# A change to a kernel

A Trainium2 kernel in raw Bass. Each change is traced through the code before it is run; then its result is given, and at the end why.

## The inputs

From the reference program:

~~~python
kernel_name = 'mk_xattn_ffn_d1_seqx_r4_282c24'
~~~

The reference program's inputs, by name, type and shape:

~~~text
x: float32 [32, 256, 256]
ctx_1024: float32 [32, 120, 256]
L0_xattn_Wq: float32 [256, 256]
L0_xattn_Wk: float32 [256, 256]
L0_xattn_Wv: float32 [256, 256]
L0_xattn_Wp: float32 [256, 256]
L0_xattn_bp: float32 [256]
L0_ffn_norm_weight: float32 [256]
L0_ffn_router_weight: float32 [16, 256]
L0_ffn_router_bias: float32 [16]
L0_ffn_fc1_weight: float32 [16, 1024, 256]
L0_ffn_fc1_bias: float32 [16, 1024]
L0_ffn_fc2_weight: float32 [16, 256, 1024]
L0_ffn_fc2_bias: float32 [16, 256]
~~~

## The kernel

This version passes the check below. Parts that the changes do not touch are left out, as marked.

~~~python
import concourse.bass as bass
from concourse import mybir
from contextlib import ExitStack
FP32 = mybir.dt.float32
FP32R = mybir.dt.float32r
BF16 = mybir.dt.bfloat16
FP16 = mybir.dt.float16
I32 = mybir.dt.int32
U32 = mybir.dt.uint32
ALU = mybir.AluOpType
ACT = mybir.ActivationFunctionType
AX = mybir.AxisListType
P = 128
B, S, D = 32, 256, 256
M = 120
H, DH = 16, 16
KD = D // P
TB = S // P
N = B * S
NT = N // P
E = 16
F = 1024
KF = F // P
CAP = N // E
NC = 8
CT = N // NC
TC = NT // NC
GT = CAP // P
# ... lines 29 to 39 left out
FE = 2
def attention_phase(nc, ctx, sem, bank, ident, L, search_consts, x, ctxT, wq, wk, wv, wp, bp, nw, rw, rb, out, xn_table):
    def sb(name, shape, dt):
        return ctx.enter_context(nc.sbuf_tensor(name, shape, dt))
# ... lines 44 to 94 left out
    pool_const, dve_const, search_const = sem("pool_const"), sem("dve_const"), sem("search_const")
# ... lines 96 to 117 left out
    def known(b):
        return isinstance(b, int)
    def batch(i, c, off):
        b, j = 2 * i + c - off, i + (c - off) // 2
        return b, (c - off) % 2, j, not known(b) or 0 <= b < B
    def run(eng, step, first, last):
        lo = last + 2 + (last + 2) % 2
        hi = (B + first) // 2 * 2
# ... lines 126 to 130 left out
        for s in range(hi, B + last):
# ... lines 132 to 134 left out
    def _(sp):
        def load_x(b, u):
            sp.dma_start(X[u][:, :, :], x[bass.ds(b, 1), :, :].rearrange("o (t p) d -> p (o t) d", p=P)) \
                .then_inc(x_loaded[u], 16)
        def load_ctx(b, u):
            sp.dma_start(CTX[u][:, :, :], ctxT[bass.ds(b, 1), :, :].rearrange("o (k p) m -> p (o k) m", p=P)) \
# ... lines 141 to 143 left out
        for t, w, loaded in ((wk_sb, wk, wk_loaded), (wq_sb, wq, w_loaded), (wv_sb, wv, w_loaded), (wp_sb, wp, w_loaded)):
            sp.dma_start(t[:, :, :], w.rearrange("(k p) c -> p k c", p=P)).then_inc(loaded, 16)
        sp.dma_start(bp_sb[:, :], bp.rearrange("(o d) -> o d", o=1).to_broadcast([P, D])).then_inc(w_loaded, 16)
        load_x(1, 1)
        load_ctx(1, 1)
        sp.dma_start(nw_sb[:, :], nw).then_inc(w_loaded, 16)
        sp.dma_start(rw_sb[:, :, :], rw.rearrange("(k p) e -> p k e", p=P)).then_inc(w_loaded, 16)
        sp.dma_start(rb_sb[:, :], rb.rearrange("(o d) -> o d", o=1).to_broadcast([P, E])).then_inc(w_loaded, 16)
        sp.wait_ge(pool_const, NCONST)
        sp.wait_ge(dve_const, 6)
        for u in range(2):
            sp.dma_start(KX[u][MAX_ROW:P:HP, :, :, :, :].bitcast(FP32).rearrange("p n f e m -> p (n f e m)"), ones[:, :]) \
                .then_inc(ones_moved, 16)
        def hold(s, value):
            wait(sp, s, value)
            if not known(value):
                sp.sem_inc(sp_passed, 1)
        def step(i, c):
            def attended():
                b, u, j, live = batch(i, c, 0)
                if live:
# ... lines 165 to 167 left out
                    sp.dma_start(OC[:, :, :].rearrange("p g q -> p (g q)"), PVS[0:P:2, :, :]).then_inc(oc_moved, 16)
            def row_sums():
                b, u, j, live = batch(i, c, 0)
                if live:
# ... lines 172 to 174 left out
                    sp.dma_start(RC[:, :, :].rearrange("p g q -> p (g q)"), PVS[1:P:2, :, :]).then_inc(rc_moved, 16)
            def maxima():
                b, u, j, live = batch(i, c, -1)
                if live:
                    hold(nmT_ready, b + 1)
                    sp.dma_start(QX[u][MAX_ROW:P:HP, :, :].bitcast(FP32), NMT[:, :].bitcast(FP32)).then_inc(max_moved[u], 16)
            def clear_maxima():
                b, u, j, live = batch(i, c, -2)
                if live:
                    hold(score_done, HN * (b - 1))
                    if known(b) and b < 2:
                        hold(dve_const, 6)
                    sp.dma_start(QX[u][MAX_ROW:P:HP, :, :].bitcast(FP32), no_max[:, :]).then_inc(qx_moved[u], 16)
            def queries(term, part, ready):
                b, u, j, live = batch(i, c, -2)
                if live:
                    hold(ready, b + 1)
                    hold(score_done, HN * (b - 1))
                    sp.dma_start(QX[u][term:P:4, :, :].bitcast(FP32).rearrange("p (n e) q -> p n (e q)", e=HE),
                                 part[:, :, :].bitcast(FP32).rearrange("p e q -> p (e q)")).then_inc(qx_moved[u], 16)
            def keys(term, part, ready):
                b, u, j, live = batch(i, c, -2)
                if live:
                    hold(ready, b + 1)
                    hold(score_done, HN * (b - 1))
                    sp.dma_start(KX[u][term:P:4, :, :, :, :].bitcast(FP32).rearrange("p n f e m -> p n (f e m)"),
                                 part[:, :, :, :].bitcast(FP32).rearrange("p f e m -> p (f e m)")).then_inc(kx_moved[u], 16)
            def rows():
                b, u, j, live = batch(i, c, -3)
                if live and not (known(b) and b < 2):
# ... lines 205 to 207 left out
            def context():
                b, u, j, live = batch(i, c, -3)
                if live and not (known(b) and b < 2):
# ... lines 211 to 213 left out
            def store_x1():
                b, u, j, live = batch(i, c, 2)
                if live:
                    hold(x1_ready, b + 1)
                    sp.dma_start(out[bass.ds(b, 1), :, :].rearrange("o (t p) d -> p (o t) d", p=P),
                                 X1[u][:, :, :]).then_inc(x1_stored[u], 16)
            def store_xn2():
                b, u, j, live = batch(i, c, 4)
                if live:
                    hold(xn2_ready, b + 1)
                    sp.dma_start(xn_table.rearrange("(p t) d -> p t d", t=NT)[:, bass.ds(TB * b, TB), :],
# ... lines 225 to 234 left out
            rows()
# ... lines 236 to 239 left out
        run(sp, step, -3, 4)
        for u in range(2):
            sp.wait_ge(x1_stored[u], 16 * (B // 2))
            sp.wait_ge(xn2_stored[u], 16 * (B // 2))
    @block.gpsimd
    def _(pool):
# ... lines 246 to 255 left out
        def step(i, c):
# ... lines 257 to 264 left out
            def normalise(src, mv, rstd, dst, ready):
                pool.sem_inc(pool_passed, 1)
                for t in range(TB):
                    ins = pool.tensor_scalar(dst[:, t, :], src[:, t, :], mv[:, t, 0:1], rstd[:, t:t + 1],
# ... lines 269 to 283 left out
            def rows2():
                b, u, j, live = batch(i, c, 2)
                if live:
                    wait(pool, xn2T_done, b - 1)
                    wait(pool, xn2_stored[u], 16 * j)
                    pool.wait_ge(rstd2_ready, b + 1)
                    normalise(X1[u], mv2[u], rstd2[u], XN2[u], xn2_ready)
            def residual():
                b, u, j, live = batch(i, c, -1)
                if live:
                    if known(b) and b == 0:
                        pool.wait_ge(w_loaded, 16 * 7)
                    wait(pool, x1_ready, b - 1)
                    pool.tensor_tensor(XB[u][:, :, :], X[u][:, :, :],
                                       bp_sb[:, :].rearrange("p (o d) -> p o d", o=1).to_broadcast([P, TB, D]),
                                       ALU.add).then_inc(xb_ready, 1)
            deviations(-2, mv1, ve1, rstd1, 1.0, EPS, stats1_ready, ve1_ready, rstd1_ready)
            rows1()
# ... lines 302 to 310 stand in the diff
        act.activation(warm[:, :], minus_half[:, 0:1], ACT.Exp)
        def step(i, c):
            def exp(k):
                b, u, j, live = batch(i, c, 0)
                if live:
                    act.wait_ge(score_done, HN * b + k // 2 + 1)
                    wait(act, pv_done, HN * (b - 2) + k // 2 + 1)
                    act.activation(PT[u][0:M, HE * k:HE * (k + 1), :], score_bank[k % 2][0:M, :], ACT.Exp, scale=SCALE) \
                        .then_inc(exp_ready, 1)
            def keep_pv(half, ready):
                b, u, j, live = batch(i, c, 0)
                if live:
                    act.wait_ge(pv_done, HN * b + 2 * (half + 1))
                    wait(act, oc_moved, 16 * b)
                    wait(act, rc_moved, 16 * b)
                    act.activation(PVS[:, half, :], pv_bank[half][:, :], ACT.Copy).then_inc(ready, 1)
            def rows():
                b, u, j, live = batch(i, c, -2)
# ... lines 329 to 354 left out
            def keys():
                b, u, j, live = batch(i, c, -2)
                if live:
# ... lines 358 to 361 left out
                    if known(b) and b == 0:
# ... lines 363 to 366 left out
            def rows2():
                b, u, j, live = batch(i, c, 3)
                if live:
                    act.wait_ge(xn2T_done, b + 1)
                    wait(act, logit_done, b - 1)
                    if known(b) and b == 0:
# ... lines 373 to 387 left out
            rows2()
            keep_pv(1, pvs1_ready)
            rows()
# ... lines 391 to 394 left out
    def _(dve):
# ... lines 396 to 400 left out
        def step(i, c):
# ... lines 402 to 425 left out
            def rows():
# ... lines 427 to 480 left out
            rows()
# ... lines 482 to 484 left out
    def _(pe):
        pe.wait_ge(pool_const, 2)
        pe.wait_ge(wk_loaded, 16)
        def step(i, c):
            def transpose_rows(dst, src, done):
                for k in range(KD):
                    for t in range(TB):
                        ins = pe.transpose(dst[:, k * S + t * P:k * S + (t + 1) * P], src[:, t, k * P:(k + 1) * P],
                                           ident[:, :])
                ins.then_inc(done, 1)
            def keys():
                b, u, j, live = batch(i, c, -3)
                if live:
                    pe.wait_ge(ctx_loaded[u], 16 * (j + 1))
                    if known(b) and b < 3:
# ... lines 500 to 507 left out
            def rows():
                b, u, j, live = batch(i, c, -2)
                if live:
                    pe.wait_ge(xn_ready, b + 1)
                    if known(b) and b < 2:
                        wait(pe, xnT_ready, b)
                    elif known(b) and b < 6:
# ... lines 515 to 518 left out
            def queries():
                b, u, j, live = batch(i, c, -2)
                if live:
                    if known(b) and b == 0:
                        pe.wait_ge(w_loaded, 16 * 7)
                    pe.wait_ge(xnT_ready, b + 1)
                    if known(b) and b < 5:
# ... lines 526 to 533 left out
            def values():
                b, u, j, live = batch(i, c, -2)
                if live:
                    pe.wait_ge(ctx_loaded[u], 16 * (j + 1))
                    if known(b) and b < 2:
                        wait(pe, va_ready, b)
                    elif known(b) and b == 2:
# ... lines 541 to 546 left out
            def max_scores(q):
                b, u, j, live = batch(i, c, -1)
                if live:
                    t, n = q // HN, q % HN
                    if q == 0:
                        if known(b) and b == 0:
# ... lines 553 to 560 left out
            def maxima():
                b, u, j, live = batch(i, c, -1)
                if live:
                    pe.wait_ge(max_ready, NQ * (b + 1))
                    if known(b) and b + 1 >= B:
# ... lines 566 to 583 left out
            def weigh(k, off):
                b, u, j, live = batch(i, c, off)
                if live:
                    if k == 0:
                        if known(b) and b + 1 >= B:
# ... lines 589 to 592 left out
                    if k == 2:
                        if known(b) and b + 2 >= B:
# ... lines 595 to 603 left out
            def project():
                b, u, j, live = batch(i, c, 1)
                if live:
                    pe.wait_ge(oT_ready, b + 1)
                    if known(b) and b + 1 >= B:
# ... lines 609 to 616 left out
            def rows2():
                b, u, j, live = batch(i, c, 3)
                if live:
                    pe.wait_ge(xn2_ready, b + 1)
                    if known(b) and b + 4 >= B:
                        pe.wait_ge(ql_ready, B)
# ... lines 623 to 626 left out
            def router_logits():
                b, u, j, live = batch(i, c, 3)
                if live:
                    pe.wait_ge(xn2T_ready, b + 1)
                    if known(b) and b + 4 >= B:
                        pe.wait_ge(nmT_ready, B)
# ... lines 633 to 640 left out
            rows2()
# ... lines 642 to 651 left out
            rows()
# ... lines 653 to 665 left out
def search_constants(pool, consts, same_e, same_e_below, same_e16, zero_row):
    pool.memset(same_e[:, :], 0.0).then_inc(consts, 1)
    pool.memset(zero_row[:, :], 0.0).then_inc(consts, 1)
    n = 2
    for k in range(-(NC - 1), NC):
        pool.wait_ge(consts, n)
        pool.affine_select(out=same_e[:, :], in_=same_e[:, :], compare_op=ALU.not_equal, fill=1.0, base=k * E,
                           pattern=[[-1, P]], channel_multiplier=1).then_inc(consts, 1)
        n += 1
    pool.wait_ge(consts, n)
    pool.affine_select(out=same_e_below[:, :], in_=same_e[:, :], compare_op=ALU.is_gt, fill=0.0, base=0,
                       pattern=[[1, P]], channel_multiplier=-1).then_inc(consts, 1)
    pool.tensor_copy(same_e16[:, :], same_e[:, :]).then_inc(consts, 1)
def sum_experts(eng, tree, src, ready):
    for k, dst in enumerate(tree):
# ... lines 681 to 683 left out
        eng.tensor_tensor(dst[:, :, :], src[:, :, 0:w], src[:, :, w:2 * w], ALU.add).then_inc(ready, 1)
        src = dst
def routed_phase(nc, ctx, sem, bank, ident, L, search_consts, slot_table, first_ranks, xn_table, w1T, b1, w2T, b2, nw, out):
    def sb(name, shape, dt):
        return ctx.enter_context(nc.sbuf_tensor(name, shape, dt))
    def pair(name, shape, dt):
        return [sb(f"{name}{u}", shape, dt) for u in range(2)]
    same_e, same_e_below, same_e16, zero_row = search_consts
    probs = sb("probs", [P, NT, E], FP32)
    W1, W2 = sb("W1", [P, KD, F], FP32), sb("W2", [P, KF, D], FP32)
# ... lines 694 to 696 left out
    XG = pair("XG", [P, GT, D], FP32)
# ... lines 698 to 700 left out
    ones16 = sb("ones16", [P, P], FP16)
    spread = sb("spread", [P, E, NC, TC], FP16)
# ... lines 703 to 705 left out
    row_f, row_of = sb("row_f", [P, E, GT], FP32), sb("row_of", [P, E + 2, GT], I32)
    rows2 = sb("rows2", [P, 2, GT, 2 * P], FP32)
    RI = pair("RI", [P, GT], I32)
    FR, first_place = pair("FR", [P, GT, P], FP32), pair("first_place", [P, GT], FP32)
    before = sb("before", [P, GT, P], FP16)
# ... lines 711 to 717 left out
    B2 = pair("B2", [P, D], FP32)
    II, IO = pair("II", [P, GT], I32), pair("IO", [P, GT], I32)
    GK = pair("GK", [P, GT], FP32)
    XTH, XTL = pair("XTH", [P, KD, CAP], FP32R), pair("XTL", [P, KD, CAP], FP32R)
    hf4 = sb("hf4", [P, 4, CAP], FP32)
    HH, HL = pair("HH", [P, KF, CAP], FP32R), pair("HL", [P, KF, CAP], FP32R)
    Y0 = sb("Y0", [P, GT, D], FP32)
    C = pair("C", [P, GT, D], FP32)
    ranked2 = sb("ranked2", [P, 2, CT], FP32)
    cand, missed, both = (sb(n, [P, 1], U32) for n in ("cand", "missed", "both"))
    bit = [sb(f"bit{u}", [P, 1], U32) for u in range(2)]
    missed_i, cand_i = (sb(n, [P, 1], I32) for n in ("missed_i", "cand_i"))
    count16 = sb("count16", [P, 1], FP16)
    counts = sb("counts", [P, 2], FP32)
    need = sb("need", [P, 8], FP32)
    warm_gelu = sb("warm_gelu", [P, 1], FP32)
    HF = [hf4[:, n, :] for n in range(4)]
    RK = [rows2[:, u, :, :] for u in range(2)]
    picked = [picked2[:, u, :, :] for u in range(2)]
    prefix, chosen = ranked2[:, 0, :], ranked2[:, 1, :]
    first_rows = [ranked2[:, u, :].rearrange("p (r w) -> p r w", w=2 * P) for u in range(2)]
    table_rows = rows2[:, :, :, :].rearrange("p u r w -> p (u r w)").rearrange("p (j s q) -> p j s q", s=2, q=P)
    W1_1 = HH[1][:, :, :].rearrange("p f (s k c) -> p s k f c", s=2, k=KD)
    mx, rsm = gate_total, no_gate
    LT = hf4[:, 0:2, :].rearrange("p n s -> p (n s)")
    junk = hf4[:, 2:4, :].rearrange("p n s -> p (n s)")
    LP = junk.rearrange("p (j q) -> p j q", j=TC)
    eq = Y0[:, :, :].rearrange("p g d -> p (g d)")
    gt = picked2[:, :, :, :].rearrange("p u r q -> p (u r q)")
    eq_count, gt_count = (C[u][:, :, :].rearrange("p g d -> p (g d)") for u in range(2))
    taken, gates = eq_count.rearrange("p (t e) -> p t e", e=E), gt_count.rearrange("p (j q) -> p j q", j=TC)
    expl = rows2[:, 0, :, :].rearrange("p r w -> p (r w)").rearrange("p (t e) -> p t e", e=E)
    tree_at = rows2[:, 1, :, :].rearrange("p r w -> p (r w)")
    tree, start = [], 0
    for k in range(4):
        w = NT * (E >> (k + 1))
        tree.append(tree_at[:, start:start + w].rearrange("p (t e) -> p t e", t=NT))
        start += w
    xt_bank = bank[0:2]
    h_bank = bank[2:6]
    y_bank = bank[6:8]
    last_bank = [bank[0], bank[1], bank[6], bank[7]]
    logits_t, cnt_bank, first_ends_bank = bank[0:2], bank[2], bank[3]
    ends_bank, taken_bank, gates_bank = bank[4:6], bank[6:8], bank[6:8]
    lp_ready, lt_done = sem("lp_ready"), sem("lt_done")
    step_dve, bit_ready = sem("step_dve"), sem("bit_ready")
    count_ready, total_done = sem("count_ready"), sem("total_done")
# ... lines 765 to 771 stand in the diff
    gathered = [sem(f"gathered{u}") for u in range(2)]
    first_ranked = [sem(f"first_ranked{u}") for u in range(2)]
    first_gated = [sem(f"first_gated{u}") for u in range(2)]
    ranked = [sem(f"ranked{u}") for u in range(2)]
    rank_consts, spread_ready, ends_done, ends_ready = (sem(n) for n in ("rank_consts", "spread_ready", "ends_done", "ends_ready"))
    below_ready, tile_ready, row_ready = sem("below_ready"), sem("tile_ready"), sem("row_ready")
    ri_ready, place_ready, idx_ready = sem("ri_ready"), sem("place_ready"), sem("idx_ready")
    gate_picked, gate_found = sem("gate_picked"), sem("gate_found")
    taken_done, gate_step, gates_ready = sem("taken_done"), sem("gate_step"), sem("gates_ready")
    gates_t_done, table_ready = sem("gates_t_done"), sem("table_ready")
    xt_done, xth_ready, xt_ready = sem("xt_done"), sem("xth_ready"), sem("xt_ready")
    h_done, hf_ready, hh_ready, hl_ready = sem("h_done"), sem("hf_ready"), sem("hh_ready"), sem("hl_ready")
    y_done, y0_ready, c_ready = sem("y_done"), sem("y0_ready"), sem("c_ready")
    added, gk_ready = sem("added"), sem("gk_ready")
    last_done, last_ready, last_c = sem("last_done"), sem("last_ready"), sem("last_c")
    pool_passed, dve_passed = sem("pool_passed_e"), sem("dve_passed_e")
    block = ctx.enter_context(nc.Block())
    @block.sync
    def _(sp):
        def load_1(e):
            sp.wait_ge(w1l_ready, 2 * e)
            sp.dma_start(W1[:, :, :], w1T[bass.ds(e, 1), :, :].rearrange("o (k p) f -> p (o k) f", p=P)) \
                .then_inc(w1_loaded, 16)
        def load_2(e):
            sp.wait_ge(w2l_ready, e)
            sp.dma_start(W2[:, :, :], w2T[bass.ds(e, 1), :, :].rearrange("o (k p) d -> p (o k) d", p=P)) \
                .then_inc(w2_loaded, 16)
        def load_b(e, u, first=False):
            if not first:
                sp.wait_ge(y0_ready, e)
            sp.dma_start(B2[u][:, :], b2[bass.ds(e, 1), :].to_broadcast([P, D])).then_inc(b2_loaded[u], 16)
        sp.dma_start(W1[:, :, :], w1T[0:1, :, :].rearrange("o (k p) f -> p (o k) f", p=P)).then_inc(w1_loaded, 16)
        sp.dma_start(W2[:, :, :], w2T[0:1, :, :].rearrange("o (k p) d -> p (o k) d", p=P)).then_inc(w2_loaded, 16)
        sp.dma_start(NW[:, :], nw).then_inc(c_loaded, 16)
        sp.dma_start(B1[:, :], b1).then_inc(c_loaded, 16)
        load_b(0, 0, True)
        load_b(1, 1, True)
        load_1(1)
        load_2(1)
        load_1(2)
        sp.wait_ge(prefix_ready, 1)
        for e in range(FE):
# ... lines 814 to 821 stand in the diff
        load_2(3)
        load_b(3, 1)
        with sp.Fori(2, E // 2) as i:
            for u in range(2):
                load_1(2 * i + u)
                load_2(2 * i + u)
# ... lines 828 to 835 stand in the diff
            e = 2 * i + u
            pool.wait_ge(ri_ready, e - 1)
            pool.sem_inc(pool_passed, 1)
            lookup(RK[u], slot_table, RI[u], ranked[u])
        def gather(i, u):
            e = 2 * i + u
            pool.wait_ge(idx_ready, e + 1)
            pool.wait_ge(xt_done, e - 1)
            pool.sem_inc(pool_passed, 1)
            lookup(XG[u], xn_table, II[u], gathered[u])
        def add_up(i, u, first):
            e = 2 * i + u
            pool.wait_ge(c_ready, e + 1)
            if not first:
                pool.wait_ge(added, 16 * GT * e)
            pool.sem_inc(pool_passed, 1)
            for g in range(GT):
                pool.indirect_dma_start(out=out, in_=C[u][:, g, :], in_offset=None, compute_op=ALU.add,
# ... lines 854 to 858 left out
                  allow_small_or_imprecise_dtypes=True).then_inc(rank_consts, 1)
        pool.iota(p_row[:, :], pattern=[[1, P]], base=0, channel_multiplier=0,
                  allow_small_or_imprecise_dtypes=True).then_inc(rank_consts, 1)
        pool.memset(row_of[:, E:E + 2, :], 0).then_inc(rank_consts, 1)
        pool.memset(ones16[:, :], 1.0).then_inc(rank_consts, 1)
        pool.wait_ge(mx_ready, 1)
        pool.tensor_tensor(expl, L[:, :, :], mx[:, :, :].to_broadcast([P, NT, E]), ALU.subtract).then_inc(lx_ready, 1)
        pool.wait_ge(ex_ready, 1)
        sum_experts(pool, tree, expl, sum_ready)
        pool.wait_ge(w1h_ready, 2)
        pool.tensor_tensor(W1L[:, :, :], W1[:, :, :], W1H[:, :, :].bitcast(FP32), ALU.subtract).then_inc(w1l_ready, 2)
        pool.wait_ge(w2h_ready, 1)
        pool.tensor_tensor(W2L[:, :, :], W2[:, :, :], W2H[:, :, :].bitcast(FP32), ALU.subtract).then_inc(w2l_ready, 1)
        pool.wait_ge(w1h_ready, 4)
        for k in range(KD):
            pool.tensor_tensor(W1_1[:, 1, k, :, :], W1[:, k, :].rearrange("p (f c) -> p f c", c=P),
                               W1_1[:, 0, k, :, :].bitcast(FP32), ALU.subtract).then_inc(w1l_ready, 1)
        pool.wait_ge(rsm_ready, 1)
# ... lines 877 to 893 stand in the diff
        add_up(0, 0, True)
        gather(2, 0)
        ranks(3, 0)
        add_up(0, 1, False)
        gather(2, 1)
        with pool.Fori(2, E // 2 - 2) as i:
            ranks(i + 1, 1)
            add_up(i - 1, 0, False)
            gather(i + 1, 0)
            ranks(i + 2, 0)
            add_up(i - 1, 1, False)
            gather(i + 1, 1)
        ranks(E // 2 - 1, 1)
        add_up(E // 2 - 3, 0, False)
        gather(E // 2 - 1, 0)
        add_up(E // 2 - 3, 1, False)
        gather(E // 2 - 1, 1)
        add_up(E // 2 - 2, 0, False)
        add_up(E // 2 - 2, 1, False)
        add_up(E // 2 - 1, 0, False)
        for g in range(GT):
            pool.wait_ge(last_c, g + 1)
            if g == 0:
                pool.wait_ge(added, 16 * GT * (E - 1))
            pool.indirect_dma_start(out=out, in_=C[1][:, g, :], in_offset=None, compute_op=ALU.add,
                                    out_offset=bass.IndirectOffsetOnAxis(ap=IO[1][:, g:g + 1], axis=0)).then_inc(added, 16)
        pool.wait_ge(added, 16 * GT * E)
    @block.vector
    def _(dve):
        n = [0]
        def then(ins):
            n[0] += 1
            ins.then_inc(step_dve, 1)
            dve.wait_ge(step_dve, n[0])
        def decide(turn, r):
            m = 3 * ROUNDS * turn + (base + 3 * r)
            dve.tensor_scalar(junk, LT, cand[:, :].bitcast(FP32), None, ALU.is_ge, ALU.add,
                              accum_out=count16[:, :]).then_inc(count_ready, 1)
# ... lines 932 to 943 stand in the diff
        dve.tensor_reduce(mx[:, :, 0], L[:, :, :], axis=AX.X, op=ALU.max).then_inc(mx_ready, 1)
        dve.wait_ge(lt_done, 1)
        for j in range(2):
            ins = dve.tensor_copy(LT[:, 512 * j:512 * (j + 1)], logits_t[j][:, :])
        then(ins)
        dve.tensor_scalar(junk, LT, 0.0, None, ALU.is_ge, ALU.add, accum_out=count16[:, :]).then_inc(count_ready, 1)
        dve.memset(bit[0][:, :], 1 << 30).then_inc(bit_ready, 1)
        dve.wait_ge(total_done, 1)
        then(dve.tensor_scalar(missed_i[:, :], cnt_bank[:, 0:1], GMAX, None, ALU.is_lt))
        then(dve.tensor_scalar(cand_i[:, :], missed_i[:, :], 31, 31, ALU.logical_shift_left, ALU.arith_shift_right))
        dve.wait_ge(bit_ready, 1)
        then(dve.tensor_scalar(cand[:, :], cand_i[:, :].bitcast(U32), bit[0][:, :], None, ALU.bitwise_xor))
        base = n[0]
        for r in range(31 % ROUNDS):
            decide(0, r)
        with dve.Fori(0, 31 // ROUNDS) as turn:
            for r in range(31 % ROUNDS, 31 % ROUNDS + ROUNDS):
                decide(turn, r)
# ... lines 962 to 964 left out
        thr = cand[:, :].bitcast(FP32)
        dve.tensor_scalar(gt, LT, thr, None, ALU.is_gt, ALU.add, accum_out=counts[:, 0:1]).then_inc(step_dve, 1)
        dve.tensor_scalar(eq, LT, thr, None, ALU.is_equal, ALU.add, accum_out=counts[:, 1:2]).then_inc(step_dve, 1)
        n[0] += 2
        dve.wait_ge(step_dve, n[0])
# ... lines 970 to 978 left out
        def spread_of(lo, hi):
            dve.tensor_tensor(spread[:, lo:hi, :, :],
                              ident[:, :].rearrange("p (c e o) -> p e c o", e=E, o=1)[:, lo:hi, :, :].to_broadcast([P, hi - lo, NC, TC]),
                              prefix[:, P - 1:CT:P].rearrange("p (a b j) -> p a b j", a=1, b=1).to_broadcast([P, hi - lo, NC, TC]),
# ... lines 983 to 985 left out
        def tiles(g):
# ... lines 987 to 998 left out
            dve.tensor_copy(row_of[:, lo:hi, :], row_f[:, lo:hi, :]).then_inc(row_ready, 1)
        def gate_values():
            dve.wait_ge(taken_done, 1)
            dve.wait_ge(probs_ready, 1)
# ... lines 1003 to 1016 left out
            dve.tensor_tensor(gates.rearrange("p j (c e) -> p c j e", e=E), probs[:, :, :].rearrange("p (c j) e -> p c j e", j=TC),
                              gate_scale[:, :, :].rearrange("p (c j) o -> p c j o", j=TC).to_broadcast([P, NC, TC, E]),
                              ALU.mult).then_inc(gates_ready, 1)
        def next_rows(e, u):
            dve.tensor_copy(RI[u][:, :], row_of[:, bass.ds(e + 2, 1), :].rearrange("p o r -> p (o r)")).then_inc(ri_ready, 1)
        def numbers(e, u, at):
            tile = tile_of[:, bass.ds(e, 1), :].rearrange("p o r -> p (o r)")
            dve.scalar_tensor_tensor(II[u][:, :], at[u][:, :], float(NT), tile, ALU.mult, ALU.add)
            dve.scalar_tensor_tensor(out_row[:, bass.ds(e, 1), :].rearrange("p o r -> p (o r)"), tile, float(P), at[u][:, :],
                                     ALU.mult, ALU.add).then_inc(idx_ready, 1)
# ... lines 1027 to 1039 left out
        def find_first(u):
            dve.wait_ge(first_ranked[u], 16 * GT)
            count(u, FR, first_place, range(GT))
            dve.wait_ge(place_ready, u + 1)
            numbers(u, u, first_place)
# ... lines 1045 to 1047 left out
        def find(i, u, r):
# ... lines 1049 to 1052 left out
            if r == GT - 1:
                dve.wait_ge(gathered[u], 16 * GT * i)
# ... lines 1055 to 1064 left out
        def split_1(e, half):
# ... lines 1066 to 1068 left out
            dve.tensor_tensor(W1L[:, :, fs], W1[:, :, fs], W1H[:, :, fs].bitcast(FP32), ALU.subtract).then_inc(w1l_ready, 1)
# ... lines 1070 to 1073 left out
        def columns(i, u):
            e = 2 * i + u
            dve.wait_ge(xt_done, e + 1)
            for k in range(KD):
                ins = dve.tensor_scalar(XTH[u][:, k, :], xt_bank[k][:, :], NW[:, k:k + 1], None, ALU.mult)
            ins.then_inc(xth_ready, 1)
            dve.wait_ge(xth_ready, e + 1)
            for k in range(KD):
                ins = dve.scalar_tensor_tensor(XTL[u][:, k, :], xt_bank[k][:, :], NW[:, k:k + 1],
                                               XTH[u][:, k, :].bitcast(FP32), ALU.mult, ALU.subtract)
            ins.then_inc(xt_ready, 1)
# ... lines 1085 to 1094 left out
        def contributions(i, u, first=False):
# ... lines 1096 to 1102 left out
            dve.wait_ge(idx_ready, e + 1)
# ... lines 1104 to 1115 left out
        def turn(i, u):
            e = 2 * i + u
            split_1(e, 0)
            split_1(e, 1)
            columns(i, u)
            find_gates(i + u, 1 - u)
            contributions(i - 1, u, False)
            split_2(e - 1)
            hidden(i, u)
        dve.wait_ge(rank_consts, 5)
        dve.wait_ge(prefix_ready, 1)
        spread_of(0, 2)
        dve.wait_ge(ends_done, 1)
        ends_of(0, 2, first_ends_bank[:, 0:2 * NT])
        dve.wait_ge(ends_ready, 1)
        tiles(0)
        then(dve.scalar_tensor_tensor(eq, eq_count, need[:, 4:5], eq, ALU.is_le, ALU.mult))
        dve.tensor_tensor(chosen, gt, eq, ALU.add).then_inc(chosen_ready, 1)
        spread_of(2, E)
        find_first(0)
        gate_values()
# ... lines 1137 to 1143 stand in the diff
        next_rows(0, 0)
# ... lines 1145 to 1156 stand in the diff
            if f < GT:
                find(1, 0, f)
            low(0, 1, f)
        split_1(2, 0)
        split_1(2, 1)
        columns(1, 0)
        pick_first(0)
        pick_first(1)
        find_gates(1, 0)
        for r in range(GT):
            find(1, 1, r)
        find_gates(1, 1)
        contributions(0, 0, True)
        split_2(1)
        hidden(1, 0)
        tiles(3)
        split_1(3, 0)
        split_1(3, 1)
        columns(1, 1)
        find_gates(2, 0)
        contributions(0, 1, True)
        split_2(2)
        hidden(1, 1)
        tiles(4)
        with dve.Fori(2, E // 2 - 1) as i:
            turn(i, 0)
            turn(i, 1)
        turn(E // 2 - 1, 0)
        split_1(E - 1, 0)
        split_1(E - 1, 1)
        columns(E // 2 - 1, 1)
# ... lines 1188 to 1194 stand in the diff
        dve.wait_ge(added, 16 * GT * (E - 2))
        dve.wait_ge(c_ready, E - 1)
        dve.wait_ge(idx_ready, E)
        dve.tensor_copy(IO[1][:, :], out_row[:, E - 1, :])
        dve.wait_ge(gate_found, E)
        dve.tensor_copy(GK[1][:, :], all_gates[:, E - 1, :]).then_inc(gk_ready, 1)
        dve.wait_ge(gk_ready, E)
        dve.wait_ge(b2_loaded[1], 16 * (E // 2))
        for g in range(GT):
            dve.wait_ge(last_done, g + 1)
            dve.tensor_tensor(Y0[:, g, :], last_bank[g][:, 0:D], B2[1][:, :], ALU.add).then_inc(last_ready, 1)
            dve.wait_ge(last_ready, g + 1)
            dve.tensor_scalar(C[1][:, g, :], Y0[:, g, :], GK[1][:, g:g + 1], None, ALU.mult).then_inc(last_c, 1)
    @block.scalar
    def _(act):
        def split_1(e, half):
            fs = slice(F // 2 * half, F // 2 * (half + 1))
            act.wait_ge(w1_loaded, 16 * (e + 1))
            act.wait_ge(h_done, KF * e - KF // 2 * (1 - half))
            act.activation(W1H[:, :, fs], W1[:, :, fs], ACT.Copy).then_inc(w1h_ready, 1)
# ... lines 1215 to 1228 left out
        def hidden(i, u, first=False):
            e = 2 * i + u
            for f in range(KF):
                gelu(i, u, f)
                if f == 0 and not first:
                    act.wait_ge(y_done, e - 1)
                if f:
                    high(i, u, f - 1)
            high(i, u, KF - 1)
        act.wait_ge(lx_ready, 1)
        act.activation(expl, expl, ACT.Exp).then_inc(ex_ready, 1)
        act.wait_ge(w1_loaded, 16)
        act.activation(W1H[:, :, :], W1[:, :, :], ACT.Copy).then_inc(w1h_ready, 2)
        act.wait_ge(w2_loaded, 16)
        act.activation(W2H[:, :, :], W2[:, :, :], ACT.Copy).then_inc(w2h_ready, 1)
        act.wait_ge(w1_loaded, 32)
        for k in range(KD):
            act.activation(W1_1[:, 0, k, :, :], W1[:, k, :].rearrange("p (f c) -> p f c", c=P), ACT.Copy).then_inc(w1h_ready, 1)
        act.wait_ge(c_loaded, 32)
        act.activation(warm_gelu[:, :], NW[:, 0:1], ACT.Gelu)
        act.wait_ge(prefix_ready, 1)
        act.wait_ge(probs_ready, 1)
        act.activation(table_rows[:, :, 0, :], prefix.rearrange("p (j q) -> p j q", q=P), ACT.Copy)
        act.wait_ge(gates_t_done, 1)
        for k in range(2):
            ins = act.activation(table_rows[:, TC // 2 * k:TC // 2 * (k + 1), 1, :],
                                 gates_bank[k][:, :].rearrange("p (j q) -> p j q", q=P), ACT.Copy)
        ins.then_inc(table_ready, 1)
        hidden(0, 0, True)
        hidden(0, 1, True)
        with act.Fori(1, E // 2 - 1) as i:
            for u in range(2):
                split_1(2 * i + u, 0)
                split_1(2 * i + u, 1)
                split_2(2 * i + (u - 1))
                hidden(i, u)
        split_1(E - 2, 0)
        split_1(E - 2, 1)
        split_2(E - 3)
        hidden(E // 2 - 1, 0)
        split_1(E - 1, 0)
# ... lines 1270 to 1282 stand in the diff
    def _(pe):
        pe.wait_ge(lp_ready, 1)
        for j in range(TC):
            ins = pe.transpose(logits_t[j // 4][:, P * (j % 4):P * (j % 4 + 1)], LP[:, j, :], ident[:, :])
        ins.then_inc(lt_done, 1)
        def total(turn, r):
            pe.wait_ge(count_ready, ROUNDS * turn + (r + 1))
            pe.matmul(cnt_bank[:, 0:1], same_e16[:, :], count16[:, :], start=True, stop=True).then_inc(total_done, 1)
        for r in range(32 % ROUNDS or ROUNDS):
            total(0, r)
        with pe.Fori(1, 32 // ROUNDS) as turn:
            for r in range(ROUNDS):
                total(turn, r)
        pe.wait_ge(count_ready, 33)
        pe.matmul(cnt_bank[:, 0:2], same_e[:, :], counts[:, :], start=True, stop=True)
        pe.matmul(cnt_bank[:, 2:4], same_e_below[:, :], counts[:, :], start=True, stop=True).then_inc(total_done, 1)
        def columns(i, u, first=False):
            e = 2 * i + u
            pe.wait_ge(gathered[u], 16 * GT * (i + 1))
            if not first:
                pe.wait_ge(xt_ready, e)
            for k in range(KD):
                for g in range(GT):
                    ins = pe.transpose(xt_bank[k][:, g * P:(g + 1) * P], XG[u][:, g, k * P:(k + 1) * P], ident[:, :])
            ins.then_inc(xt_done, 1)
# ... lines 1308 to 1315 left out
            for k in range(KD):
                ins = three(h_bank[f % 4][:, :], high[k], low[k], XTH[u][:, k, :], XTL[u][:, k, :], k == 0, k == KD - 1)
            ins.then_inc(h_done, 1)
        def up(i, u, fs, first=False):
            e = 2 * i + u
            for f in fs:
                w = slice(f * P, (f + 1) * P)
                if f == 0:
                    pe.wait_ge(xt_ready, e + 1)
                if f % (KF // 2) == 0:
                    pe.wait_ge(w1l_ready, 2 * e + 2 * f // KF + 1)
                product(i, u, f, [W1H[:, k, w] for k in range(KD)], [W1L[:, k, w] for k in range(KD)], first)
        def up_1():
            pe.wait_ge(xt_ready, 2)
            pe.wait_ge(w1l_ready, 4)
            for f in range(KF):
                product(0, 1, f, [HH[1][:, f, k * P:(k + 1) * P] for k in range(KD)],
                        [HH[1][:, f, (KD + k) * P:(KD + k + 1) * P] for k in range(KD)])
# ... lines 1334 to 1348 stand in the diff
                  start=True, stop=True).then_inc(ends_done, 1)
        pe.wait_ge(chosen_ready, 1)
        for j in range(TC):
            ins = pe.transpose(taken_bank[j // 4][:, P * (j % 4):P * (j % 4 + 1)], chosen[:, P * j:P * (j + 1)], ident[:, :])
        ins.then_inc(taken_done, 1)
        pe.wait_ge(spread_ready, 2)
        pe.matmul(ends_bank[0][:, 0:6 * NT], ones16[:, :], spread[:, 2:8, :, :].rearrange("p e c j -> p (e c j)"),
                  start=True, stop=True)
        pe.matmul(ends_bank[1][:, :], ones16[:, :], spread[:, 8:16, :, :].rearrange("p e c j -> p (e c j)"),
                  start=True, stop=True).then_inc(ends_done, 1)
        pe.wait_ge(gates_ready, 1)
# ... lines 1360 to 1383 stand in the diff
            for g in range(GT // 2):
                ins = down_block(last_bank[g][:, 0:D], 1, g, f)
                if f == KF - 1:
                    ins.then_inc(last_done, 1)
        pe.wait_ge(y0_ready, E)
        for g in range(GT // 2, GT):
            for f in range(KF):
                ins = down_block(last_bank[g][:, 0:D], 1, g, f)
            ins.then_inc(last_done, 1)
def program(nc, x, ctxT, wq, wk, wv, wp, bp, nw, rw, rb, w1T, b1, w2T, b2, out):
    xn_table = nc.dram_tensor("xn_table", [N, D], FP32, kind="Internal").ap()
    slot_table = nc.dram_tensor("slot_table", [E * NT, 2 * P], FP32, kind="Internal").ap()
    first_ranks = nc.dram_tensor("first_ranks", [FE * NT, P], FP32, kind="Internal").ap()
    with ExitStack() as ctx:
        def sem(name):
            return ctx.enter_context(nc.semaphore(name))
        bank = [ctx.enter_context(nc.psum_tensor(f"bank{n}", [P, 512], FP32)) for n in range(8)]
        ident = ctx.enter_context(nc.sbuf_tensor("ident", [P, P], FP32))
        L = ctx.enter_context(nc.sbuf_tensor("L", [P, NT, E], FP32))
        search_consts = [ctx.enter_context(nc.sbuf_tensor(name, shape, dt)) for name, shape, dt in
                         (("same_e", [P, P], FP32), ("same_e_below", [P, P], FP32), ("same_e16", [P, P], FP16),
                          ("zero_row", [P, CT], FP32))]
        with ExitStack() as phase:
            attention_phase(nc, phase, sem, bank, ident, L, search_consts, x, ctxT, wq, wk, wv, wp, bp, nw, rw, rb, out, xn_table)
        with ExitStack() as phase:
            routed_phase(nc, phase, sem, bank, ident, L, search_consts, slot_table, first_ranks, xn_table, w1T, b1, w2T, b2,
                         nw, out.rearrange("b s d -> (b s) d"))
def kernel(**inputs):
# ... lines 1412 to 1434 left out
    out = nc.dram_tensor("out_dram", (B, S, D), FP32, kind="ExternalOutput").ap()
# ... lines 1436 to 1438 left out
~~~

## The check

Each version is built for the chip and then run in the instruction-level simulator with its race detector on. The run must end, and the outputs must be finite and agree with the reference within bounds. A version can fail by a data race, a semaphore race, a deadlock, NaN or inf, wrong values, a read of memory that it has not written, or a refusal by the build. The simulator fills memory that was never written with NaN and refuses most reads of bytes that still belong to an earlier tile.

## Change 1, to the kernel above

~~~diff
--- before.py
+++ after.py
@@ -302,9 +302,10 @@
             attended()
             residual()
             rows2()
+            if known(i) and 2 * i + c == B - 1:
+                search_constants(pool, search_const, *search_consts)
             deviations(1, mv2, ve2, rstd2, 1.0 + EPS, EPS * EPS, stats2_ready, ve2_ready, rstd2_ready)
         run(pool, step, -2, 2)
-        search_constants(pool, search_const, *search_consts)
     @block.scalar
     def _(act):
         act.wait_ge(pool_const, NCONST)
@@ -765,7 +766,7 @@
     mx_ready, lx_ready, ex_ready = sem("mx_ready"), sem("lx_ready"), sem("ex_ready")
     sum_ready, rsm_ready, probs_ready = sem("sum_ready"), sem("rsm_ready"), sem("probs_ready")
     need_ready, prefix_ready, chosen_ready = sem("need_ready"), sem("prefix_ready"), sem("chosen_ready")
-    first_stored, slot_stored = sem("first_stored"), sem("slot_stored")
+    first_stored, early_stored, slot_stored = sem("first_stored"), sem("early_stored"), sem("slot_stored")
     w1_loaded, w2_loaded, c_loaded = sem("w1_loaded"), sem("w2_loaded"), sem("c_loaded")
     w1h_ready, w1l_ready, w2h_ready, w2l_ready = (sem(n) for n in ("w1h_ready", "w1l_ready", "w2h_ready", "w2l_ready"))
     b2_loaded = [sem(f"b2_loaded{u}") for u in range(2)]
@@ -814,8 +815,12 @@
             sp.dma_start(first_ranks.rearrange("(e c j) p -> e c (j p)", e=FE, c=NC)[e], prefix[e:P:E, :]) \
                 .then_inc(first_stored, 16)
         sp.wait_ge(table_ready, 1)
-        sp.dma_start(slot_table.rearrange("(e c j) w -> c e (j w)", e=E, c=NC),
-                     table_rows.rearrange("p j s q -> p (j s q)")).then_inc(slot_stored, 16)
+        rows = table_rows.rearrange("p j s q -> p (j s q)")
+        for e in (2, 0, 1, 3):
+            sp.dma_start(slot_table.rearrange("(e c j) w -> e c (j w)", e=E, c=NC)[e], rows[e:P:E, :]).then_inc(early_stored, 16)
+        for c in range(NC):
+            sp.dma_start(slot_table.rearrange("(e c j) w -> c e (j w)", e=E, c=NC)[c, 4:E, :], rows[E * c + 4:E * (c + 1), :]) \
+                .then_inc(slot_stored, 16)
         load_2(2)
         load_b(2, 0)
         load_1(3)
@@ -828,8 +833,8 @@
                 load_b(2 * i + u, u)
     @block.gpsimd
     def _(pool):
-        def lookup(dst, table, rows, done):
-            for g in range(GT):
+        def lookup(dst, table, rows, done, gs=range(GT)):
+            for g in gs:
                 pool.indirect_dma_start(out=dst[:, g, :], out_offset=None, in_=table,
                                         in_offset=bass.IndirectOffsetOnAxis(ap=rows[:, g:g + 1], axis=0)).then_inc(done, 16)
         def ranks(i, u):
@@ -877,17 +882,20 @@
         pool.tensor_tensor(probs[:, :, :], expl, rsm[:, :, :].to_broadcast([P, NT, E]), ALU.mult).then_inc(probs_ready, 1)
         pool.wait_ge(first_stored, 16 * FE)
         pool.wait_ge(row_ready, 1)
-        for u in range(2):
-            lookup(FR[u], first_ranks, row_of[:, u, :], first_ranked[u])
-        for u in range(2):
-            pool.wait_ge(idx_ready, u + 1)
-            lookup(XG[u], xn_table, II[u], gathered[u])
-        pool.wait_ge(slot_stored, 16)
+        lookup(FR[0], first_ranks, row_of[:, 0, :], first_ranked[0])
+        lookup(FR[1], first_ranks, row_of[:, 1, :], first_ranked[1], range(GT // 2))
+        pool.wait_ge(idx_ready, 1)
+        lookup(XG[0], xn_table, II[0], gathered[0])
+        lookup(FR[1], first_ranks, row_of[:, 1, :], first_ranked[1], range(GT // 2, GT))
+        pool.wait_ge(idx_ready, 2)
+        lookup(XG[1], xn_table, II[1], gathered[1])
+        pool.wait_ge(early_stored, 64)
         ranks(1, 0)
         for u in range(2):
             lookup(first_rows[u], slot_table, row_of[:, u, :], first_gated[u])
         gather(1, 0)
         ranks(1, 1)
+        pool.wait_ge(slot_stored, 16 * NC)
         ranks(2, 0)
         gather(1, 1)
         ranks(2, 1)
@@ -932,12 +940,12 @@
             dve.tensor_scalar(bit[(r + 1) % 2][:, :], bit[r % 2][:, :], 1, None, ALU.logical_shift_right) \
                 .then_inc(bit_ready, 1)
             dve.wait_ge(bit_ready, ROUNDS * turn + (r + 2))
-            dve.tensor_tensor(both[:, :], cand[:, :], bit[(r + 1) % 2][:, :], ALU.bitwise_xor).then_inc(step_dve, 1)
+            dve.tensor_scalar(both[:, :], cand[:, :], bit[(r + 1) % 2][:, :], None, ALU.bitwise_xor).then_inc(step_dve, 1)
             dve.wait_ge(total_done, ROUNDS * turn + (r + 2))
             dve.tensor_scalar(missed[:, :], cnt_bank[:, 0:1], GMAX, bit[r % 2][:, :], ALU.is_lt, ALU.mult) \
                 .then_inc(step_dve, 1)
             dve.wait_ge(step_dve, m + 2)
-            dve.tensor_tensor(cand[:, :], both[:, :], missed[:, :], ALU.bitwise_xor).then_inc(step_dve, 1)
+            dve.tensor_scalar(cand[:, :], both[:, :], missed[:, :], None, ALU.bitwise_xor).then_inc(step_dve, 1)
             dve.wait_ge(step_dve, m + 3)
         dve.tensor_copy(LP.rearrange("p j (c e) -> p j c e", e=E),
                         L[:, :, :].rearrange("p (c j) e -> p j c e", j=TC)).then_inc(lp_ready, 1)
@@ -1137,7 +1145,6 @@
         dve.wait_ge(ends_done, 2)
         ends_of(2, 8, ends_bank[0][:, 0:6 * NT])
         ends_of(8, 16, ends_bank[1][:, :])
-        find_first(1)
         dve.wait_ge(ends_ready, 3)
         tiles(1)
         dve.wait_ge(row_ready, 2)
@@ -1145,12 +1152,13 @@
         next_rows(1, 1)
         dve.wait_ge(c_loaded, 32)
         columns(0, 0)
+        find_first(1)
         dve.wait_ge(table_ready, 1)
         dve.sem_inc(y0_ready, 1)
         for f in range(KF):
             if f == 2:
                 tiles(2)
-            if f == KF // 2:
+            if f == 5:
                 columns(0, 1)
             low(0, 0, f)
         for f in range(KF):
@@ -1188,7 +1196,7 @@
         contributions(E // 2 - 2, 1)
         split_2(E - 2)
         for f in range(KF):
-            if f == KF // 2:
+            if f == 2:
                 contributions(E // 2 - 1, 0)
                 split_2(E - 1)
             low(E // 2 - 1, 1, f)
@@ -1270,13 +1278,13 @@
         split_1(E - 1, 1)
         split_2(E - 2)
         for f in range(KF):
-            if f == KF // 2:
+            if f == 2:
                 high(E // 2 - 1, 1, f - 1)
                 split_2(E - 1)
             gelu(E // 2 - 1, 1, f)
             if f == 0:
                 act.wait_ge(y_done, E - 2)
-            if f and f != KF // 2:
+            if f and f != 2:
                 high(E // 2 - 1, 1, f - 1)
         high(E // 2 - 1, 1, KF - 1)
     @block.tensor
@@ -1334,15 +1342,20 @@
         def down_block(o, u, g, f):
             w = slice(g * P, (g + 1) * P)
             return three(o, HH[u][:, f, w], HL[u][:, f, w], W2H[:, f, :], W2L[:, f, :], f == 0, f == KF - 1)
-        def down(i, u):
+        def down(i, u, between=None):
             e = 2 * i + u
             pe.wait_ge(y0_ready, e + 1)
             pe.wait_ge(w2l_ready, e + 1)
             pe.wait_ge(hl_ready, KF * (e + 1))
             for g in range(GT):
+                if g == GT // 2 and between:
+                    columns(*between)
                 for f in range(KF):
                     ins = down_block(y_bank[g // 2][:, (g % 2) * D:(g % 2 + 1) * D], u, g, f)
             ins.then_inc(y_done, 1)
+        def keep_clock(times):
+            for _ in range(times):
+                pe.matmul(first_ends_bank[:, :], ones16[:, :], spread[:, 8:16, :, :].rearrange("p e c j -> p (e c j)"), start=True, stop=True)
         pe.wait_ge(rank_consts, 5)
         pe.wait_ge(spread_ready, 1)
         pe.matmul(first_ends_bank[:, 0:2 * NT], ones16[:, :], spread[:, 0:2, :, :].rearrange("p e c j -> p (e c j)"),
@@ -1360,24 +1373,23 @@
         for j in range(TC):
             ins = pe.transpose(gates_bank[j // 4][:, P * (j % 4):P * (j % 4 + 1)], gates[:, j, :], ident[:, :])
         ins.then_inc(gates_t_done, 1)
+        keep_clock(3)
         columns(0, 0, True)
-        up(0, 0, range(KF // 2), True)
+        keep_clock(5)
+        up(0, 0, range(5), True)
         columns(0, 1)
-        up(0, 0, range(KF // 2, KF), True)
+        up(0, 0, range(5, KF), True)
         up_1()
         with pe.Fori(0, E // 2 - 2) as i:
             for u in range(2):
-                columns(i + 1, u)
-                down(i, u)
+                down(i, u, (i + 1, u))
                 up(i + 1, u, range(KF))
-        columns(E // 2 - 1, 0)
-        down(E // 2 - 2, 0)
+        down(E // 2 - 2, 0, (E // 2 - 1, 0))
         up(E // 2 - 1, 0, range(KF))
-        columns(E // 2 - 1, 1)
-        down(E // 2 - 2, 1)
-        up(E // 2 - 1, 1, range(KF // 2))
+        down(E // 2 - 2, 1, (E // 2 - 1, 1))
+        up(E // 2 - 1, 1, range(2))
         down(E // 2 - 1, 0)
-        up(E // 2 - 1, 1, range(KF // 2, KF))
+        up(E // 2 - 1, 1, range(2, KF))
         pe.wait_ge(w2l_ready, E)
         for f in range(KF):
             pe.wait_ge(hl_ready, KF * (E - 1) + (f + 1))
~~~

### Trace

1. The hunks in diff order:
- Pool: `search_constants(...)` moves from after `run(pool, step, -2, 2)` into the step with `2 * i + c == B - 1`. Semaphore `search_const`; buffers `same_e`, `same_e_below`, `same_e16`, `zero_row`.
- A new semaphore `early_stored`.
- SP: one `slot_table` store becomes four (`early_stored`) plus eight (`slot_stored`), from `table_rows`.
- `lookup` takes `gs`.
- Pool: the FR and XG lookups are reordered, with waits on `early_stored` 64 and `slot_stored` 16*NC.
- DVE `decide`: two `tensor_tensor` xors become `tensor_scalar` with a pointer scalar.
- DVE: `find_first(1)` moves after `columns(0, 0)`, and `columns(0, 1)` moves to f == 5.
- DVE and ACT tail: `KF // 2` becomes 2.
- PE: `down` gets `between`, `keep_clock` writes bank 3, and the splits become 5 and 2.

2. Does `search_constants` run exactly once? For Pool, `first` = -2 and `last` = 2, so `hi = (32 - 2) // 2 * 2` = 30. The tail loop covers s = 30..33. With s = 31, i = 15 and c = 1, so 2i + c = 31 = B - 1 and i is known. The prologue ends near `lo` = 4. It is therefore emitted once, and its waits are on increments that Pool itself issued earlier. The four tensors are allocated in `program`, outside both phases, so nothing aliases them. That closes.

3. The stores, sizes first. N = 32*256 = 8192, NT = 64, E = 16, NC = 8, TC = 8, CAP = 512, GT = 4. `slot_table` is [E * NT, 2 * P] = [1024, 256]. `table_rows` comes from `rows2` [128, 2, 4, 256], that is 2048 floats per partition, seen as j = 8, s = 2, q = 128. So `rows` is [128, 2048].

4. Which partition holds which expert? `gates.rearrange("p j (c e) -> p c j e", e=E)` puts column c*16 + e into the transposes, so partition 16c + e of `table_rows` belongs to chunk c, expert e. `rows[e:P:E, :]` with e = 2 takes partitions 2, 18, 34, 50, 66, 82, 98, 114. That is eight rows, one expert over all chunks: shape [8, 2048].

5. The matching destination is `slot_table.rearrange("(e c j) w -> c e (j w)", e=E, c=NC)[e]`. The rearranged view has dims c = 8, e = 16, (j w) = 8*256 = 2048. The index `[e]` falls on the first dim, which is c in this view. The result is [16, 2048]: chunk 2 with all sixteen experts. Does this agree with the source? The source has 8*2048 = 16384 elements and the destination 16*2048 = 32768. They differ by a factor of two. The neighbouring `first_ranks` store uses `"(e c j) p -> e c (j p)"` before `[e]`, giving [8, 1024] against `prefix[e:P:E, :]` [8, 1024], which agrees. The early store has the other order and does not agree, for each of e = 2, 0, 1, 3.

6. Could a broadcast or a reshape reconcile them? The source carries no `to_broadcast`; its counts 8 and 2048 are plain slices. A copy cannot fill 32768 destination elements from 16384 source elements. The shapes are Python constants, so the mismatch exists when `dma_start` is traced, before anything executes. If the sizes were somehow accepted, chunk c = e of every expert would receive one expert's rows from other chunks, so table data would be wrong for the early lookups.

7. The second set is `[c, 4:E, :]` on the same view: [12, 2048]. Its source `rows[E * c + 4:E * (c + 1), :]` for c = 0 is partitions 4..15, and for c = 7 is 116..127, twelve rows each. That agrees and names the correct experts. The counts on the semaphores are 4*16 = 64 and 8*16 = 128, matching `early_stored, 64` and `16 * NC`, both full totals as the Trainium skill's DMA page requires of completion waits.

8. Is the Pool reorder a cycle with DVE? Pool issues FR[0], half of FR[1], waits `idx_ready` 1, gathers XG[0], then the rest of FR[1], then waits `idx_ready` 2. DVE's `find_first(0)` needs only `first_ranked[0]` 64. DVE then reaches `columns(0, 0)`, which needs `xt_done` 1, which PE gives after `gathered[0]` 64; `find_first(1)` follows with `first_ranked[1]` 64, reached by 2 + 2 lookups. No cycle appears. Store-before-lookup for experts 0..3 would be covered by the early stores, and `ranks(2, 0)` onwards by the later wait.

9. Are the xors legal? `tensor_scalar(both, cand, bit, None, ALU.bitwise_xor)` has U32 throughout, and the Trainium skill's page on DVE scalar operands says that a 4-byte pointer scalar reaches the lane as raw bits in bit-vector mode. `cand` reads `both` and `missed` after `step_dve` m + 2. Closed.

10. `keep_clock` writes bank 3 from `ones16` and `spread`. `spread_ready` 2 precedes it on PE. The DVE reads of `first_ends_bank` precede `dve.wait_ge(ends_ready, 1)`, and PE has waited on `gates_ready`, which DVE signals later. Bank 3's next use is `up(0, 0, ...)` on the same PE queue, whose matmuls complete in program order. Closed.

11. Tail: PE runs up f 0..1, then `down(E // 2 - 1, 0)`, then 2..7; ACT and DVE switch at f == 2 alike. `f % (KF // 2) == 0` still fires at f = 4 inside `range(2, KF)`. `down` with `between` writes banks 0 and 1, while y uses 6 and 7. The bodies of `contributions`, `product` and `split_2` are partly left out, so their exact counts remain unread; no cycle shows in the printed lines.

12. Weighing: the early store's mismatch of [16, 2048] against [8, 2048] is certain and is met while the instruction is built, ahead of any schedule effect. Wrong table contents would be second, only if the shapes were let through. The forecast is that the build refuses the kernel at the first of the four early stores.

Verdict before the run: the build refuses it (chance of passing: 3 in 100).

### Result

The version failed with a data race.

~~~text
RaceCondition: Single-core race (core 0)
WRITE(rows2) without proper synchronization with prior op READ(rows2) that updates slot_stored to 16, but this WRITE only waited on slot_stored >= 0. Both are SDMA packets (numbered per (queue, engine) ring, over the whole run, in the order their producers registered them): prior is packets on HWDGE queue of SP (qSPDynamicHW) engines 0,1,2,3,4,5,6,7,8,9,10,11 (#473 on engine 0); current is packets on SWDGE queue 0 (qPoolDynamic) engines 0,1,2,3,4,5,6,7,8,9,10,11,12,13,14,15 (#16 on engine 0): different DMA queues, and nothing but a waited semaphore orders packets across queues. Remedy: wait th [cut]
Prior Instruction I-3737 :  SP DMACopy out=[dt.float32@slot_table_set+65536:[[16384, 12], [1, 2048]]] in=[dt.float32@rows2_set+8192:[[2048, 12], [1, 2048]]] queue=qSPDynamicHW mode=Copy oob_is_err=True cce_op=AluOpType.bypass single_packet=False ant_dge_precooked=True  update:S[slot_stored]+=16
Current Instruction I-3881 :  PL DMACopy out=[dt.float32@rows2_set:[[2048, 128], [1, 256]]] in=[dt.float32@slot_table_set:[[256, 1024], [1, 256]], dt.int32@RI0_set:[[4, 128], [1, 1]], R[Pool_last_index_3879]] queue=qPoolDynamic mode=Copy oob_is_err=True cce_op=AluOpType.bypass single_packet=False ant_dge_precooked=False  update:S[ranked0]+=16
~~~

## Trying a fix

The message pairs the SP store on `slot_stored`, reading 12 partitions of `rows2`, with a Pool lookup through `RI0` that writes all 128. Its remedy text is cut. The offset 8192 is 4 * 2048, so the prior store is the one for c = 0. `table_rows` and `RK` are both views of `rows2`. The change made `ranks(1, 0)` wait only for `early_stored` 64, which counts the stores of experts 0 to 3. The eight stores on `slot_stored` may still be reading when `RK[0]` is overwritten. Having expert 2 in the table answers the read, not the reuse of the source. `ranks(1, 1)` has the same slip on `RK[1]`. The wait for 16 * NC must precede both; the wait on `early_stored` must stay, since the other semaphore does not count those stores.

~~~diff
--- before.py
+++ after.py
@@ -891,4 +891,5 @@
         lookup(XG[1], xn_table, II[1], gathered[1])
         pool.wait_ge(early_stored, 64)
+        pool.wait_ge(slot_stored, 16 * NC)
         ranks(1, 0)
         for u in range(2):
@@ -896,5 +897,4 @@
         gather(1, 0)
         ranks(1, 1)
-        pool.wait_ge(slot_stored, 16 * NC)
         ranks(2, 0)
         gather(1, 1)
~~~

Eight stores raise `slot_stored` to 128 and four raise `early_stored` to 64, so every read of `table_rows` and every write of `slot_table` has ended before either half of `rows2` is overwritten. SP issues the twelve stores back to back after `table_ready`, with no wait on Pool between them, so the earlier wait closes no cycle. The overlap of `ranks(1, 0)` with the late stores is given up. A fault hidden in the reordered PE and DVE tail is the remaining risk. Chance of passing: 86 in 100.

The patched version passed the check.

The run confirms that no reported race is left in the simulator; the patched version was not run on a chip. The patch cures the fault but orders more than it needs: the `first_rows` lookups write `ranked2`, not `rows2`, yet now also wait for the late stores. Every lookup from `ranks(1, 0)` through `ranks(1, 1)` loses its overlap with the late stores, so splitting the stores no longer lets any Pool lookup start early.

## Why change 1 failed

The deciding rule comes from the Trainium skill's DMA page: only a waited completion semaphore orders DMAs on different queues. The four early completions therefore prove nothing about the eight later reads of the same buffer.

Before the change a single store read the whole of `table_rows`, and `pool.wait_ge(slot_stored, 16)` stood before `ranks(1, 0)`. That one wait both published the table and released its source.

A chip could be harmed too: a late store could copy looked-up rows into `slot_table`.

The trace in hindsight. Step 5 went wrong. It attributed `"(e c j) w -> c e (j w)"` to the early stores, but the diff prints `"(e c j) w -> e c (j w)"` there. `[e]` therefore selects an expert, giving [8, 2048] against a source of [8, 2048]. Steps 6 and 12 built a certain refusal on that misreading.

Besides looking for a cycle, step 8 asked only whether rows are stored before lookups read them: "Store-before-lookup for experts 0..3 would be covered by the early stores". It never asked whether the lookup's destination was still being read. Step 3 had even derived `table_rows` from `rows2`, but did not set it beside `RK`. Step 7's counts 64 and 128 are right, but it checked totals and not what each wait releases.

To carry over. When one store's completion wait is split into an early and a late one, check every write issued between the two waits against the source buffer of the late stores, through its aliases, as well as the readers of the stored data. Recopy a rearrange string exactly before resting a shape mismatch on it.
